# A change to a kernel

A Trainium2 kernel in raw Bass. Each change is traced through the code before it is run; then its result is given, and at the end why.

## The inputs

From the reference program:

~~~python
kernel_name = 'mk_flamingo_gated_d1_seqx_r4_d6f9ee'
~~~

The reference program's inputs, by name, type and shape:

~~~text
x: float32 [16, 100, 512]
ctx_512: float32 [16, 361, 128]
g_xattn: float32 [1]
g_ffn: float32 [1]
L0_xattn_Wq: float32 [512, 512]
L0_xattn_Wkv_expand: float32 [1024, 128]
L0_xattn_Wout: float32 [512, 512]
L0_ffn_router_w: float32 [512, 8]
L0_ffn_gate_w: float32 [8, 512, 1024]
L0_ffn_up_w: float32 [8, 512, 1024]
L0_ffn_down_w: float32 [8, 1024, 512]
~~~

## The kernel

This version passes the check below. Parts that the changes do not touch are left out, as marked.

~~~python
from contextlib import ExitStack
import concourse.bass as bass
from concourse import mybir
F32 = mybir.dt.float32
F32R = mybir.dt.float32r
BF16 = mybir.dt.bfloat16
I32 = mybir.dt.int32
ALU = mybir.AluOpType
ACT = mybir.ActivationFunctionType
AX = mybir.AxisListType
P = 128
BANK = 512
# ... lines 13 to 15 left out
class Signal:
    def __init__(self, sem, per, credit=0):
        self.sem, self.per, self.credit = sem, per, credit
    def after(self, turn, count):
        return turn * self.per + (self.credit + count)
class Chain:
    def __init__(self, eng, sem, per):
        self.eng, self.sem, self.per = eng, sem, per
        self.turn, self.base, self.count = 0, 0, 0
    def begin(self, turn, base):
# ... lines 26 to 35 left out
def flamingo_block(nc, x, ctx, g_xattn, g_ffn, Wq, Wkv, Wout, router_w, gate_w, up_w, down_w, out):
    B, S, H = x.shape
    L = ctx.shape[2]
    E, _, I = gate_w.shape
    HD = 32
    NH = H // HD
    T = B * S
    KC = H // P
    CB = 4
    NCH = B // CB
    CT = CB * S
    HP = P // HD
    NT = CB * KC
# ... lines 49 to 56 left out
    NJ = 4
# ... lines 58 to 65 stand in the diff
    xf = x.rearrange("b s d -> (b s) d")
# ... lines 67 to 70 left out
    x2_rows = nc.dram_tensor("x2_rows", [T, H], F32, kind="Internal").ap()
# ... lines 72 to 74 left out
    with st:
        def sb(name, shape, dt):
            return st.enter_context(nc.sbuf_tensor(name, shape, dt))
        def sem(name):
            return st.enter_context(nc.semaphore(name))
        ident = sb("ident", [P, P], F32)
        eye = sb("eye", [P, P], BF16)
        mask = sb("mask", [P, S], BF16)
        before = sb("before", [P, S], BF16)
        ones = sb("ones", [P, S], BF16)
        rev_e = sb("rev_e", [P, E], F32)
        tanh_x = sb("tanh_x", [P, 1], F32)
# ... lines 87 to 95 left out
        wo_hi = sb("wo_hi", [P, KC, H], F32R)
        wo_lo = sb("wo_lo", [P, KC, H], F32R)
# ... lines 98 to 108 left out
        qT = sb("qT", [P, KC, CT], F32)
        v = sb("v", [P, CB, NH, HD], F32)
# ... lines 111 to 119 stand in the diff
        x1 = sb("x1", [P, CB, XW], F32)
        x2 = sb("x2", [P, CB, H], F32)
# ... lines 122 to 128 left out
        norm1, norm2 = NormBuffers("norm1"), NormBuffers("norm2")
# ... lines 130 to 147 left out
        u_slot = sb("u_slot", [P, 1], I32)
# ... lines 149 to 157 stand in the diff
        idx_now = sb("idx_now", [P, TT], I32)
# ... lines 159 to 167 left out
        h_f = qT[:, 0:2, 0:CAP]
        wq_raw = raw[:, 0, 0:2, :].rearrange("p a b -> p (a b)").rearrange("p (o i) -> p o i", o=KC)
# ... lines 170 to 176 stand in the diff
                self.batches = slice(first, stop)
                self.scale, self.slot_i, self.tok_i = (b[stop - first < CB] for b in (scales, slots, toks))
# ... lines 179 to 186 left out
                self.rank = self.rank_from[first].rearrange("p (i e) -> p i e", e=E)
# ... lines 188 to 196 stand in the diff
        small_loaded = sem("small_loaded")
# ... lines 198 to 201 left out
        w_turned, w_hi_done, w_lo_done = sem("w_turned"), sem("w_hi_done"), sem("w_lo_done")
# ... lines 203 to 209 left out
        x_lo_done = Signal(sem("x_lo_done"), CB)
        cT_ready = Signal(sem("cT_ready"), 1, 1)
        c_hi_done = Signal(sem("c_hi_done"), 1)
# ... lines 213 to 226 stand in the diff
        ao_hi_done = Signal(sem("ao_hi_done"), CB)
        ao_lo_done = Signal(sem("ao_lo_done"), CB)
        y_ready = Signal(sem("y_ready"), CB, 1)
        x1_done = Signal(sem("x1_done"), CB, 2)
        ln2_ready = Signal(sem("ln2_ready"), 1)
        x2_done = Signal(sem("x2_done"), CB)
# ... lines 233 to 238 left out
        hot_done = Signal(sem("hot_done"), 1)
# ... lines 240 to 246 stand in the diff
        wait_passed, pe_wait_passed = sem("wait_passed"), sem("pe_wait_passed")
# ... lines 248 to 270 left out
        CONSTS = 20
# ... lines 272 to 278 stand in the diff
            sp.dma_start(gates[:, 0:1], g_xattn.rearrange("(a b) -> a b", a=1).to_broadcast([P, 1])).then_inc(small_loaded, 16)
            sp.dma_start(gates[:, 1:2], g_ffn.rearrange("(a b) -> a b", a=1).to_broadcast([P, 1])).then_inc(small_loaded, 16)
            sp.dma_start(router[:], router_w.rearrange("(k p) e -> p k e", p=P)).then_inc(small_loaded, 16)
            sp.dma_start(wkv_raw, Wkv.rearrange("(r p) l -> p r l", p=P)).then_inc(wkv_loaded, 16)
            sp.dma_start(wo_raw, Wout.rearrange("(o p) i -> p o i", p=P)).then_inc(wo_loaded, 16)
            def load_chunk(c):
# ... lines 285 to 287 left out
                sp.dma_start(ctx_t[0:S], ctx_chunk[bass.ds(c, 1)].rearrange("c s i d -> (c s) i d")).then_inc(ctx_loaded.sem, 16)
            def load_residual(c, i):
                sp.wait_ge(x1_done.sem, x1_done.after(c, i - 1))
                sp.dma_start(xr[0:S, i % 2, :], xf[bass.ds(c * CT + i * S, S), :]).then_inc(xr_loaded[i % 2].sem, 16)
# ... lines 292 to 301 stand in the diff
                if load_next:
# ... lines 303 to 340 left out
        def _(pool):
# ... lines 342 to 371 left out
                           allow_small_or_imprecise_dtypes=True).then_inc(consts, 1)
# ... lines 373 to 379 stand in the diff
            def normalise(dst, src, ln, i):
                return nc.gpsimd.tensor_scalar(dst[0:S, i, :], src[0:S, i, 0:H], ln.rstd[0:S, i:i + 1],
                                               ln.shift[0:S, i:i + 1], ALU.mult, ALU.add)
            def normalise_tokens(c, i):
                if i == 0:
                    pool.wait_ge(ln1_ready.sem, ln1_ready.after(c, 1))
                    pool.sem_inc(wait_passed, 1)
                normalise(xn, xt, norm1, i).then_inc(xn_done.sem, 1)
# ... lines 388 to 394 stand in the diff
                pool.wait_ge(slots_done.sem, slots_done.after(c, part.number + 1))
                pool.sem_inc(wait_passed, 1)
# ... lines 397 to 402 left out
            def attend(c, first, last):
# ... lines 404 to 406 left out
                for n in range(NT):
# ... lines 408 to 414 stand in the diff
# ... lines 415 to 420 left out
            for i in range(CB):
# ... lines 422 to 429 stand in the diff
            with pool.Fori(0, NCH - 2) as c:
                attend(c + 1, False, False)
            attend(NCH - 1, False, True)
            pool.wait_ge(tok_scattered.sem, tok_scattered.after(NCH - 1, 0))
# ... lines 434 to 462 left out
            def wait_sent(u):
                pool.wait_ge(rows_sent.sem, rows_sent.after(u, 16 * TT))
                pool.sem_inc(unit_sent.sem, 1)
# ... lines 466 to 472 stand in the diff
# ... lines 473 to 499 left out
        def _(act):
            def copy(dst, src):
                return nc.scalar.activation(dst, src, ACT.Copy)
            for s in (exp_done, silu_done, h_hi_done):
                act.sem_inc(s.sem, s.credit)
            def split_weights(n):
# ... lines 506 to 512 stand in the diff
            def split_context(c, bank=misc_b):
                act.wait_ge(cT_ready.sem, cT_ready.after(c, 1))
# ... lines 515 to 525 stand in the diff
            def keep_values(c, i):
                act.wait_ge(v_ready.sem, v_ready.after(c, i + 1))
                copy(v[0:S, i].rearrange("p h d -> p (h d)"), turn_b[i % 2][0:S, :]).then_inc(v_done.sem, 1)
# ... lines 529 to 535 stand in the diff
                     bank[:, 0:KC * S].rearrange("p (k s) -> p k s", k=KC)).then_inc(x2T_copied.sem, 1)
# ... lines 537 to 572 stand in the diff
# ... lines 573 to 582 left out
            for i in range(CB):
                split_token(0, i, first_token_b[i])
# ... lines 585 to 596 stand in the diff
            attend(NCH - 1, False, True)
# ... lines 598 to 642 left out
        def _(dve):
# ... lines 644 to 646 left out
            def lo_part(dst, src, hi):
                return nc.vector.tensor_tensor(dst, src, hi.bitcast(F32), ALU.subtract)
            def norm_step(ln, part, b=slice(0, CB)):
# ... lines 650 to 675 left out
            NORM_STEPS = 16
            for s in (pT_copied, x1_done, rank_used, h_done, h_lo_done, g_lo_done, rows_done, *w_lo):
                dve.sem_inc(s.sem, s.credit)
            def split_weights(n):
# ... lines 680 to 683 left out
                lo_part(lo, weight_b[n][:], hi).then_inc(w_lo_done, 1)
            def stats(c, i):
                if i == 0:
# ... lines 687 to 693 stand in the diff
            def split_context(c, bank=misc_b):
                dve.wait_ge(c_hi_done.sem, c_hi_done.after(c, 1))
                lo_part(c_lo[:], bank[:, 0:CT], c_hi[:]).then_inc(c_lo_done.sem, 1)
# ... lines 697 to 710 stand in the diff
                hi, lo = (gu_hi[:, s, w], gu_lo[:, s, w]) if w < 2 else (dn_hi[:, s], dn_lo[:, s])
                lo_part(lo, raw[:, s, w, :].rearrange("p (k n) -> p k n", k=KC if w < 2 else JC), hi).then_inc(w_lo[w].sem, 1)
            def choose(c, part, k):
# ... lines 714 to 743 left out
            CHOOSE_STEPS = 10
            def place(c, part, k):
# ... lines 746 to 759 left out
                else:
                    dve.sem_inc(rank_used.sem, 1)
            PLACE_STEPS = 6
# ... lines 763 to 777 stand in the diff
# ... lines 778 to 780 left out
                    dve.sem_inc(ln1_ready.sem, 1)
# ... lines 782 to 834 stand in the diff
                elif not first:
# ... lines 836 to 854 left out
            with dve.Fori(0, NCH - 2) as c:
                chain.begin(c + 1, done)
                attend(c + 1, False, False)
# ... lines 858 to 864 stand in the diff
                    choose(NCH - 1, part0, k - 7)
                norm_step(norm2, k, part1.batches)
            dve.wait_ge(x2_done.sem, x2_done.after(NCH - 1, CB // 2))
# ... lines 868 to 960 left out
        def _(pe):
            def three(dst, a, b, first, last):
                nc.tensor.matmul(dst, a[0], b[0], start=first, stop=False)
                nc.tensor.matmul(dst, a[0], b[1], start=False, stop=False)
                return nc.tensor.matmul(dst, a[1], b[0], start=False, stop=last)
# ... lines 966 to 968 left out
            def turn_weights(n):
# ... lines 970 to 974 left out
                elif n == 9:
                    pe.wait_ge(x_lo_done.sem, x_lo_done.after(0, 1))
                for o in range(4):
                    src = (wq_raw[:, o, n * P:(n + 1) * P] if n < 4 else wkv_raw[:, (n - 4) * 4 + o, :] if n < 6 else
# ... lines 979 to 1011 stand in the diff
                    ins = three(bank, (wkv_hi[:, r], wkv_lo[:, r]), (c_hi[:], c_lo[:]), True, True)
                else:
                    pe.wait_ge(x_lo_done.sem, x_lo_done.after(c, CB))
                    for k in range(KC):
                        ins = three(bank, (wq_hi[:, k, r], wq_lo[:, k, r]), (x_hi[:, k, :], x_lo[:, k, :]), k == 0, k == KC - 1)
                ins.then_inc(kq_ready.sem, 1)
            def values(c, i):
                if i < 2:
                    pe.wait_ge(pT_copied.sem, pT_copied.after(c, 0))
                else:
                    pe.wait_ge(v_done.sem, v_done.after(c, i - 1))
# ... lines 1023 to 1038 stand in the diff
                    pe.wait_ge(v_done.sem, v_done.after(c, CB - 1 + n))
                else:
                    pe.wait_ge(pT_copied.sem, pT_copied.after(c, n - 1))
                for h in range(HP):
                    ins = nc.tensor.transpose(turn_b[n % 2][0:S, h * S:(h + 1) * S], pn[0:S, n % DEEP, h, :], ident[0:S, 0:S])
# ... lines 1044 to 1060 stand in the diff
                pe.wait_ge(x2_done.sem, x2_done.after(c, i + 1))
                if bank is misc_b:
                    if i:
                        pe.wait_ge(x2T_copied.sem, x2T_copied.after(c, i))
                    elif last:
                        pe.wait_ge(rank_used.sem, rank_used.after(c, 0))
                    else:
                        pe.wait_ge(c_lo_done.sem, c_lo_done.after(c + 2, 1))
                for k in range(KC):
                    ins = nc.tensor.transpose(bank[:, k * S:(k + 1) * S], x2[0:S, i, k * P:(k + 1) * P], ident[0:S, 0:S])
                ins.then_inc(x2T_ready.sem, 1)
            def route(c):
                pe.wait_ge(x2T_copied.sem, x2T_copied.after(c, CB))
                for k in range(KC):
                    for i in range(CB):
                        ins = nc.tensor.matmul(whole.logits[i * HD:(i + 1) * HD, :], router_wide[:, k, :],
                                               x2T[:, k, i * S:(i + 1) * S], start=k == 0, stop=k == KC - 1,
                                               tile_position=(0, i * HD), skip_group_check=True)
# ... lines 1079 to 1086 left out
            def turn_logits(c):
                pe.wait_ge(ex_t_done.sem, ex_t_done.after(c, 1))
                pe.sem_inc(pe_wait_passed, 1)
                nc.tensor.transpose(whole.turned, ex_t[:], ident[:]).then_inc(ex_ready.sem, 1)
            def rank(c, part):
                pe.wait_ge(hot_done.sem, hot_done.after(c, part.number + 1))
                nc.tensor.matmul(part.rank_from[part.first], before[0:S, :], hot[0:S, part.batches].rearrange("p i e -> p (i e)"),
                                 start=True, stop=False, skip_group_check=True)
                for i in range(part.first, part.stop - 1):
                    nc.tensor.matmul(part.rank_from[i + 1], ones[0:S, :],
                                     hot[0:S, i:i + 1, :].to_broadcast([S, part.stop - 1 - i, E]), start=False, stop=False,
                                     skip_group_check=True)
                for i in range(part.first, part.stop):
                    ins = nc.tensor.matmul(part.total, ones[0:S, :], hot[0:S, i, :], start=False,
                                           stop=i == part.stop - 1, skip_group_check=True)
                ins.then_inc(rank_ready.sem, 1)
            def find(part):
                pe.wait_ge(in_unit_done, part.number + 1)
                for i in range(part.first, part.stop):
                    for t in range(TT):
                        ins = nc.tensor.matmul(found_b[0:TR, t:t + 1], in_unit[0:S, i, t, :], tok_less[0:S, i:i + 1],
                                               start=i == 0 and t == 0, stop=i == CB - 1, skip_group_check=True)
# ... lines 1109 to 1151 stand in the diff
            for i in range(CB):
# ... lines 1153 to 1155 left out
            for t in range(2 * KC):
                keys_or_queries(0, t)
# ... lines 1158 to 1165 stand in the diff
            attend(NCH - 1, False, True)
            pe.wait_ge(rank_used.sem, rank_used.after(NCH - 1, 0))
# ... lines 1168 to 1251 left out
~~~

## The check

Each version is built for the chip and then run in the instruction-level simulator with its race detector on. The run must end, and the outputs must be finite and agree with the reference within bounds. A version can fail by a data race, a semaphore race, a deadlock, NaN or inf, wrong values, a read of memory that it has not written, or a refusal by the build. The simulator fills memory that was never written with NaN and refuses most reads of bytes that still belong to an earlier tile.

## Change 1, to the kernel above

~~~diff
--- before.py
+++ after.py
@@ -58,8 +58,6 @@
     JW = I // NJ
     JC = JW // P
     DEEP = 3
-    SOONER = 2
-    SPARE_FROM = 14
     KEEP = HP + 2
     XW = H + 8
     assert L == P and H == KC * P and CB * S <= BANK and JW * KC == JC * H == 1024
@@ -111,9 +109,9 @@
         pr = sb("pr", [P, 2, HP, S], F32)
         pn = sb("pn", [P, DEEP, HP, S], F32)
         pT = sb("pT", [P, KEEP, HP, S], F32)
-        nmx = sb("nmx", [P, DEEP, HP], F32)
-        tot = sb("tot", [P, DEEP, HP], F32)
-        inv = sb("inv", [P, DEEP, HP], F32)
+        nmx = sb("nmx", [P, HP, KC], F32)
+        tot = sb("tot", [P, HP, KC], F32)
+        inv = sb("inv", [P, HP, KC], F32)
         ao_hi = sb("ao_hi", [P, KC, S], F32R)
         ao_lo = sb("ao_lo", [P, KC, S], F32R)
         xr = sb("xr", [P, 2, H], F32)
@@ -149,9 +147,9 @@
         u_count = sb("u_count", [P, 1], F32)
         more_units = sb("more_units", [P, 1], I32)
         units = sb("units", [1, 2 * UNITS_MAX], I32)
-        staging = sb("staging", [P, max(2 * 3 * 1024, KC * CB * HP * S)], F32)
-        raw = staging[:, 0:2 * 3 * 1024].rearrange("p (s w n) -> p s w n", s=2, w=3)
-        keys_b = staging[:, 0:KC * CB * HP * S].rearrange("p (m i j s) -> p m i j s", m=KC, i=CB, j=HP)
+        staging = sb("staging", [P, 2 * 3 * 1024], F32)
+        raw = staging[:].rearrange("p (s w n) -> p s w n", s=2, w=3)
+        kT = staging[:, 2 * 3 * 1024 - KC * CT:].rearrange("p (m t) -> p m t", m=KC)
         gu_hi = sb("gu_hi", [P, 2, 2, KC, JW], F32R)
         gu_lo = sb("gu_lo", [P, 2, 2, KC, JW], F32R)
         idx_next = sb("idx_next", [P, TT], I32)
@@ -170,7 +168,7 @@
         wo_raw = x2[:]
         wkv_raw = raw[:, 0, 2, :].rearrange("p (r l) -> p r l", l=L)
         banks = [st.enter_context(nc.psum_tensor(f"bank{i}", [P, BANK], F32)) for i in range(8)]
-        score_b, turn_b, out_b, misc_b = banks[0:3], banks[3:5], banks[5:7], banks[7]
+        score_b, turn_b, out_b, misc_b = banks[0:4], banks[4:6], banks[6], banks[7]
         class Part:
             def __init__(self, number, first, stop, bank):
                 self.number, self.first, self.stop, self.count = number, first, stop, stop - first
@@ -188,9 +186,8 @@
         whole = Part(0, 0, CB, misc_b)
         last_parts = Part(0, 0, CB // 2, misc_b), Part(1, CB // 2, CB, turn_b[1])
         weight_b = banks[0:6] + banks[4:8]
-        first_token_b, first_context_b = (banks[7], banks[0], banks[2], banks[3]), banks[6]
-        token_b = misc_b, out_b[1], misc_b, out_b[1]
-        last_row_b, found_b = banks[0:4], out_b[0]
+        first_token_b, first_context_b = (banks[7], *banks[1:4]), banks[6]
+        last_row_b, found_b = banks[0:4], turn_b[0]
         in_unit = pT[:].rearrange("p a j s -> p (a j s)")[:, 0:CB * CAP].rearrange("p (i t q) -> p i t q", i=CB, t=TT)
         gate_b, up_b, y_b, xT_b = banks[0:2], banks[2:4], banks[4:6], banks[6:8]
         wq_loaded, wo_loaded, wkv_loaded = sem("wq_loaded"), sem("wo_loaded"), sem("wkv_loaded")
@@ -213,14 +210,13 @@
         c_lo_done = Signal(sem("c_lo_done"), 1)
         kq_ready = Signal(sem("kq_ready"), 2 * KC)
         kq_done = Signal(sem("kq_done"), 2 * KC)
-        keys_zeroed = sem("keys_zeroed")
         v_ready = Signal(sem("v_ready"), CB)
         v_done = Signal(sem("v_done"), CB)
-        s_ready = Signal(sem("s_ready"), NT)
+        s_ready = Signal(sem("s_ready"), CB)
         max_done = Signal(sem("max_done"), NT)
-        exp_done = Signal(sem("exp_done"), NT, DEEP)
+        exp_done = Signal(sem("exp_done"), NT, HP)
         inv_done = Signal(sem("inv_done"), NT)
-        probs = Signal(sem("probs"), NT, DEEP)
+        probs = Signal(sem("probs"), NT, HP)
         pT_ready = Signal(sem("pT_ready"), NT, DEEP)
         pT_copied = Signal(sem("pT_copied"), NT, NT)
         o_ready = Signal(sem("o_ready"), CB, 1)
@@ -240,7 +236,8 @@
         rank_ready = Signal(sem("rank_ready"), 1)
         rank_used = Signal(sem("rank_used"), 1, 2)
         slots_done = Signal(sem("slots_done"), 1)
-        rows_stored = Signal(sem("rows_stored"), 32, 16)
+        x1_stored = Signal(sem("x1_stored"), 16, 16)
+        x2_stored = Signal(sem("x2_stored"), 16, 16)
         tok_scattered = Signal(sem("tok_scattered"), 16 * (CB + 1), 16 * 3)
         dve_chain = sem("dve_chain")
         rows_known = sem("rows_known")
@@ -272,7 +269,8 @@
         block = st.enter_context(nc.Block())
         @block.sync
         def _(sp):
-            sp.sem_inc(rows_stored.sem, rows_stored.credit)
+            sp.sem_inc(x1_stored.sem, x1_stored.credit)
+            sp.sem_inc(x2_stored.sem, x2_stored.credit)
             sp.dma_start(xt[0:S], x_chunk[0]).then_inc(xt_loaded.sem, 16)
             sp.dma_start(ctx_t[0:S], ctx_chunk[0]).then_inc(ctx_loaded.sem, 16)
             sp.dma_start(wq_raw, Wq.rearrange("(o p) i -> p o i", p=P)).then_inc(wq_loaded, 16)
@@ -292,10 +290,10 @@
             def store_x1(c):
                 sp.wait_ge(x1_done.sem, x1_done.after(c, CB))
                 sp.dma_start(x1_rows[bass.ds(c * CT, CT), 0:H].rearrange("(i s) d -> s i d", s=S), x1[0:S, :, 0:H]
-                             ).then_inc(rows_stored.sem, 16)
+                             ).then_inc(x1_stored.sem, 16)
             def store_x2(c):
                 sp.wait_ge(x2_done.sem, x2_done.after(c, CB))
-                sp.dma_start(x2_rows[bass.ds(c * CT, CT), :].rearrange("(i s) d -> s i d", s=S), x2[0:S]).then_inc(rows_stored.sem, 16)
+                sp.dma_start(x2_rows[bass.ds(c * CT, CT), :].rearrange("(i s) d -> s i d", s=S), x2[0:S]).then_inc(x2_stored.sem, 16)
             def rows_of_chunk(c, load_next):
                 for i in range(2, CB):
                     load_residual(c, i)
@@ -373,7 +371,6 @@
             nc.gpsimd.iota(first_rows[:, 0:1], [[0, 1]], base=0, channel_multiplier=1).then_inc(consts, 1)
             nc.gpsimd.iota(first_rows[:, 1:2], [[0, 1]], base=0, channel_multiplier=SLOTS).then_inc(consts, 1)
             pool.wait_ge(consts, CONSTS)
-            nc.gpsimd.memset(staging[:, 3 * 1024:], 0.0).then_inc(keys_zeroed, 1)
             nc.gpsimd.dma_start(token_table.rearrange("(p n) o -> p (n o)", p=P), empty[:]).then_inc(tok_scattered.sem, 16)
             nc.gpsimd.dma_start(unit_table[0:E, :], first_rows[:]).then_inc(tok_scattered.sem, 16)
             nc.gpsimd.dma_start(unit_table[E:UNITS_MAX, :], first_rows[0:UNITS_MAX - E, :]).then_inc(tok_scattered.sem, 16)
@@ -388,7 +385,7 @@
             def normalise_rows(c, i):
                 if i == 0:
                     pool.wait_ge(ln2_ready.sem, ln2_ready.after(c, 1))
-                    pool.wait_ge(rows_stored.sem, rows_stored.after(c, 0))
+                    pool.wait_ge(x2_stored.sem, x2_stored.after(c, 0))
                     pool.sem_inc(wait_passed, 1)
                 normalise(x2, x1, norm2, i).then_inc(x2_done.sem, 1)
             def scatter_tokens(c, part):
@@ -408,7 +405,7 @@
                     pool.wait_ge(inv_done.sem, inv_done.after(c, n + 1))
                     pool.wait_ge(pT_ready.sem, pT_ready.after(c, n + 1 - DEEP))
                     nc.gpsimd.tensor_tensor(pn[0:S, n % DEEP], pr[0:S, n % 2],
-                                            inv[0:S, n % DEEP].unsqueeze(2).to_broadcast([S, HP, S]),
+                                            inv[0:S, n % HP].unsqueeze(2).to_broadcast([S, HP, S]),
                                             ALU.mult).then_inc(probs.sem, 1)
                     if 4 <= n < 4 + CB and not first:
                         normalise_rows(c - 1, n - 4)
@@ -422,8 +419,6 @@
                 normalise_tokens(0, i)
             pool.wait_ge(small_loaded, 48)
             nc.gpsimd.tensor_copy(router_wide[:, :, 0:E], router[:]).then_inc(router_widened, 1)
-            pool.wait_ge(w_turned, 6)
-            nc.gpsimd.memset(staging[:, 0:3 * 1024], 0.0).then_inc(keys_zeroed, 1)
             nc.gpsimd.memset(x1[:], 0.0).then_inc(x1_cleared, 1)
             pool.wait_ge(tok_scattered.sem, tok_scattered.after(0, 0))
             attend(0, True, False)
@@ -466,7 +461,8 @@
             def first_slot(u):
                 return pool.value_load(units[0:1, bass.ds(u * 2 + 1, 1)], min_val=0, max_val=slot_max)
             slot_max = E * SLOTS - CAP
-            pool.wait_ge(rows_stored.sem, rows_stored.after(NCH, 0))
+            pool.wait_ge(x1_stored.sem, x1_stored.after(NCH, 0))
+            pool.wait_ge(x2_stored.sem, x2_stored.after(NCH, 0))
             pool.wait_ge(first_known, 1)
             pool.sem_inc(wait_passed, 1)
             gather_tokens(0)
@@ -506,7 +502,7 @@
                 act.wait_ge(w_turned, n + 1)
                 dst = wq_hi[:, n, :] if n < KC else wkv_hi[:, (n - 4) * 512:(n - 3) * 512] if n < 6 else wo_hi[:, n - 6, :]
                 copy(dst, weight_b[n][:]).then_inc(w_hi_done, 1)
-            def split_token(c, i, bank):
+            def split_token(c, i, bank=misc_b):
                 act.wait_ge(xT_ready.sem, xT_ready.after(c, i + 1))
                 copy(x_hi[:, :, i * S:(i + 1) * S],
                      bank[:, 0:KC * S].rearrange("p (k s) -> p k s", k=KC)).then_inc(x_hi_done.sem, 1)
@@ -515,11 +511,9 @@
                 copy(c_hi[:], bank[:, 0:CT]).then_inc(c_hi_done.sem, 1)
             def keep(c, t):
                 act.wait_ge(kq_ready.sem, kq_ready.after(c, t + 1))
-                m, bank = t // 2, score_b[(NT + t) % DEEP]
+                m, bank = t // 2, score_b[t % HP]
                 if t % 2 == 0:
-                    for j in range(HP):
-                        r = slice(j * HD, (j + 1) * HD)
-                        ins = copy(keys_b[r, m, :, j, :], bank[r, 0:CT].rearrange("p (i s) -> p i s", i=CB))
+                    ins = copy(kT[:, m, :], bank[:, 0:CT])
                 else:
                     ins = nc.scalar.activation(qT[:, m, :], bank[:, 0:CT], ACT.Copy, scale=SCALE)
                 ins.then_inc(kq_done.sem, 1)
@@ -529,7 +523,7 @@
             def split_output(c, i):
                 act.wait_ge(o_ready.sem, o_ready.after(c, i + 1))
                 act.wait_ge(y_ready.sem, y_ready.after(c, i))
-                copy(ao_hi[:], out_b[i % 2][:, 0:KC * S].rearrange("p (k s) -> p k s", k=KC)).then_inc(ao_hi_done.sem, 1)
+                copy(ao_hi[:], out_b[:, 0:KC * S].rearrange("p (k s) -> p k s", k=KC)).then_inc(ao_hi_done.sem, 1)
             def keep_normed(c, i, bank=misc_b):
                 act.wait_ge(x2T_ready.sem, x2T_ready.after(c, i + 1))
                 copy(x2T[:, :, i * S:(i + 1) * S],
@@ -537,36 +531,38 @@
             def exp_logits(c):
                 act.wait_ge(logits_ready.sem, logits_ready.after(c, 1))
                 nc.scalar.activation(ex_t[:], whole.logits, ACT.Exp, scale=-1.0).then_inc(ex_t_done.sem, 1)
+            def exponentials(c, n):
+                act.wait_ge(max_done.sem, max_done.after(c, n + 1))
+                act.wait_ge(probs.sem, probs.after(c, n - 2 + 1))
+                for h in range(KC):
+                    ins = nc.scalar.activation(pr[0:S, n % 2, h, :], score_b[n % HP][0:S, h * S:(h + 1) * S], ACT.Exp,
+                                               bias=nmx[0:S, n % HP, h:h + 1],
+                                               accum_out=tot[0:S, n % HP, h:h + 1])
+                ins.then_inc(exp_done.sem, 1)
             def attend(c, first, last):
-                sooner = SOONER if last else 0
-                for n in range(NT + 1):
-                    if n < NT:
-                        act.wait_ge(max_done.sem, max_done.after(c, n + 1))
-                        act.wait_ge(probs.sem, probs.after(c, n - 2 + 1))
-                        for h in range(HP):
-                            ins = nc.scalar.activation(pr[0:S, n % 2, h, :], score_b[n % DEEP][0:S, h * S:(h + 1) * S], ACT.Exp,
-                                                       bias=nmx[0:S, n % DEEP, h:h + 1],
-                                                       accum_out=tot[0:S, n % DEEP, h:h + 1])
-                        ins.then_inc(exp_done.sem, 1)
-                    if n < CB - 1:
-                        keep_values(c, n + 1)
-                    if n >= 8 and n % HP == 0:
-                        split_output(c, n // HP - 2)
-                    if 2 <= n < 2 + CB and not last:
-                        split_token(c + 1, n - 2, token_b[n - 2])
-                    if n == 2 + CB and not last:
+                for n in range(NT):
+                    i, r = n // HP, n % HP
+                    exponentials(c, n)
+                    if n == 0:
+                        keep_values(c, CB - 1)
+                    if r == 0 and i:
+                        split_output(c, i - 1)
+                    if 1 <= n < 1 + CB and not last:
+                        split_token(c + 1, n - 1)
+                    if n == 8 and not last:
                         split_context(c + 1)
-                    if 8 - sooner <= n < 8 - sooner + CB and not first:
-                        keep_normed(c - 1, n - 8 + sooner)
-                    if n == 14 - sooner and not first:
+                    if 8 <= n < 8 + CB and not first:
+                        keep_normed(c - 1, n - 8)
+                    if n == 13 and not first:
                         exp_logits(c - 1)
                 for t in range(2 * KC):
+                    if not last:
+                        keep(c + 1, t)
                     if t == KC:
                         split_output(c, CB - 1)
-                    if not last:
-                        keep(c + 1, t)
                 if not last:
-                    keep_values(c + 1, 0)
+                    for i in range(CB - 1):
+                        keep_values(c + 1, i)
             def split(u, j, w):
                 s = j % 2
                 act.wait_ge(raw_loaded[w][s].sem, raw_loaded[w][s].after(u, 16 * (j // 2 + 1)))
@@ -585,12 +581,12 @@
             act.wait_ge(small_loaded, 48)
             nc.scalar.activation(tanh_x[:], gates[:, 0:1], ACT.Tanh).then_inc(tanh_done, 1)
             nc.scalar.activation(tanh_f[:], gates[:, 1:2], ACT.Tanh).then_inc(tanh_done, 1)
-            act.wait_ge(keys_zeroed, 2)
             for t in range(2 * KC):
                 keep(0, t)
                 if t % 2 == 1:
                     split_weights(6 + t // 2)
-            keep_values(0, 0)
+            for i in range(CB - 1):
+                keep_values(0, i)
             attend(0, True, False)
             with act.Fori(0, NCH - 2) as c:
                 attend(c + 1, False, False)
@@ -687,7 +683,7 @@
                     dve.wait_ge(xt_loaded.sem, xt_loaded.after(c, 16))
                     dve.wait_ge(xn_done.sem, xn_done.after(c, 0))
                 link(nc.vector.bn_stats(norm1.bn[0:S, i, :], xt[0:S, i, :]))
-            def split_token(c, i, bank):
+            def split_token(c, i, bank=misc_b):
                 dve.wait_ge(x_hi_done.sem, x_hi_done.after(c, i + 1))
                 lo_part(x_lo[:, :, i * S:(i + 1) * S], bank[:, 0:KC * S].rearrange("p (k s) -> p k s", k=KC),
                         x_hi[:, :, i * S:(i + 1) * S]).then_inc(x_lo_done.sem, 1)
@@ -697,14 +693,16 @@
             def residual(c, i):
                 dve.wait_ge(y_ready.sem, y_ready.after(c, i + 1))
                 dve.wait_ge(xr_loaded[i % 2].sem, xr_loaded[i % 2].after(c, 16 * (i // 2 + 1)))
-                dve.wait_ge(rows_stored.sem, rows_stored.after(c, 0))
-                nc.vector.scalar_tensor_tensor(out=x1[0:S, i, 0:H], in0=out_b[i % 2][0:S, :], scalar=tanh_x[0:S, 0:1],
+                dve.wait_ge(x1_stored.sem, x1_stored.after(c, 0))
+                if i == 0:
+                    dve.wait_ge(x2_done.sem, x2_done.after(c, 0))
+                nc.vector.scalar_tensor_tensor(out=x1[0:S, i, 0:H], in0=out_b[0:S, :], scalar=tanh_x[0:S, 0:1],
                                                in1=xr[0:S, i % 2, :], op0=ALU.mult, op1=ALU.add).then_inc(x1_done.sem, 1)
                 dve.wait_ge(x1_done.sem, x1_done.after(c, i + 1))
                 link(nc.vector.bn_stats(norm2.bn[0:S, i, :], x1[0:S, i, 0:H]))
             def low_output(c, i):
                 dve.wait_ge(ao_hi_done.sem, ao_hi_done.after(c, i + 1))
-                lo_part(ao_lo[:], out_b[i % 2][:, 0:KC * S].rearrange("p (k s) -> p k s", k=KC), ao_hi[:]).then_inc(ao_lo_done.sem, 1)
+                lo_part(ao_lo[:], out_b[:, 0:KC * S].rearrange("p (k s) -> p k s", k=KC), ao_hi[:]).then_inc(ao_lo_done.sem, 1)
             def split(u, j, w):
                 s = j % 2
                 dve.wait_ge(w_hi[w].sem, w_hi[w].after(u, j + 1))
@@ -763,15 +761,30 @@
             def settled(step, c, part, k):
                 chain.settle()
                 step(c, part, k)
-            def spare(c, k):
-                if k < CHOOSE_STEPS:
-                    settled(choose, c, whole, k)
-            NORM_SPLIT = 4
             def first_rows_norm(c, begin, end):
                 for part in range(begin, end):
                     if part % 2 == 1 and part // 2 < PLACE_STEPS:
                         place(c - 1, whole, part // 2)
                     norm_step(norm2, part, last_parts[0].batches)
+            def row_max(c, n):
+                if n % HP == 0:
+                    dve.wait_ge(s_ready.sem, s_ready.after(c, n // HP + 1))
+                nc.vector.tensor_reduce(nmx[0:S, n % HP], score_b[n % HP][0:S, 0:KC * S].rearrange("p (h s) -> p h s", h=KC),
+                                        AX.X, ALU.max, negate=True).then_inc(max_done.sem, 1)
+            def inverse(c, n):
+                dve.wait_ge(exp_done.sem, exp_done.after(c, n + 1))
+                dve.wait_ge(probs.sem, probs.after(c, n + 1 - HP))
+                nc.vector.reciprocal(inv[0:S, n % HP], tot[0:S, n % HP]).then_inc(inv_done.sem, 1)
+            def keep_turned(c, n):
+                dve.wait_ge(pT_ready.sem, pT_ready.after(c, n + 1))
+                dve.wait_ge(o_ready.sem, o_ready.after(c, (n - KEEP) // HP + 1 if n >= KEEP else 0))
+                nc.vector.tensor_copy(pT[0:S, n % KEEP], turn_b[n % 2][0:S, 0:KC * S].rearrange("p (h s) -> p h s", h=KC)
+                                      ).then_inc(pT_copied.sem, 1)
+            def rows_norm(c, begin, end):
+                for part in range(begin, end):
+                    norm_step(norm2, part)
+                if end == NORM_STEPS:
+                    dve.sem_inc(ln2_ready.sem, 1)
             def attend(c, first, last):
                 if not last:
                     for i in range(CB):
@@ -782,53 +795,57 @@
                 if first:
                     for n in range(6, 10):
                         split_weights(n)
-                if not first:
-                    residual(c - 1, CB - 1)
-                for n in range(NT + 4):
-                    if 2 <= n < NT + 2:
-                        m = n - 2
-                        dve.wait_ge(exp_done.sem, exp_done.after(c, m + 1))
-                        dve.wait_ge(probs.sem, probs.after(c, m + 1 - DEEP))
-                        nc.vector.reciprocal(inv[0:S, m % DEEP], tot[0:S, m % DEEP]).then_inc(inv_done.sem, 1)
-                    if last and n >= SPARE_FROM:
-                        spare(c - 1, 3 * (n - SPARE_FROM))
-                    if n < NT:
-                        b = n % DEEP
-                        dve.wait_ge(s_ready.sem, s_ready.after(c, n + 1))
-                        dve.wait_ge(exp_done.sem, exp_done.after(c, n + 1 - DEEP))
-                        nc.vector.tensor_reduce(nmx[0:S, b], score_b[b][0:S, 0:HP * S].rearrange("p (h s) -> p h s", h=HP),
-                                                AX.X, ALU.max, negate=True).then_inc(max_done.sem, 1)
-                    if last and n >= SPARE_FROM:
-                        spare(c - 1, 3 * (n - SPARE_FROM) + 1)
-                    if 3 <= n < NT + 3:
-                        m = n - 3
-                        dve.wait_ge(pT_ready.sem, pT_ready.after(c, m + 1))
-                        dve.wait_ge(o_ready.sem, o_ready.after(c, (m - KEEP) // HP + 1 if m >= KEEP else 0))
-                        nc.vector.tensor_copy(pT[0:S, m % KEEP], turn_b[m % 2][0:S, 0:HP * S].rearrange("p (h s) -> p h s", h=HP)
-                                              ).then_inc(pT_copied.sem, 1)
-                    if last and n >= SPARE_FROM:
-                        spare(c - 1, 3 * (n - SPARE_FROM) + 2)
-                    if n in (9, 13, 17):
-                        low_output(c, n // HP - 2)
-                    if n == 19 and last:
-                        first_rows_norm(c, 0, NORM_SPLIT)
-                    if n in (12, 17, 19):
-                        residual(c, (n - 11) // HP)
-                    if n < 4 and not first:
-                        for part in range(n * 4, n * 4 + 4):
-                            norm_step(norm2, part)
-                        if n == 3:
-                            dve.sem_inc(ln2_ready.sem, 1)
-                    if 4 <= n < 4 + CB and not last:
-                        split_token(c + 1, n - 4, token_b[n - 4])
-                    if n == 4 + CB and not last:
+                for i in range(CB):
+                    n = HP * i
+                    row_max(c, n)
+                    if i:
+                        keep_turned(c, n - 1)
+                    row_max(c, n + 1)
+                    if i == 1 and not first:
+                        rows_norm(c - 1, 12, NORM_STEPS)
+                    row_max(c, n + 2)
+                    inverse(c, n)
+                    row_max(c, n + 3)
+                    if i == 0 and not first:
+                        residual(c - 1, CB - 1)
+                    if i:
+                        low_output(c, i - 1)
+                    inverse(c, n + 1)
+                    keep_turned(c, n)
+                    if i == 0 and not first:
+                        rows_norm(c - 1, 0, 4)
+                    if i < 2 and not last:
+                        split_token(c + 1, 2 * i)
+                    if i == 2 and not last:
                         split_context(c + 1)
-                    if n == 17 and not first and not last:
-                        for k in range(CHOOSE_STEPS):
+                    inverse(c, n + 2)
+                    keep_turned(c, n + 1)
+                    if i == 0 and not first:
+                        rows_norm(c - 1, 4, 8)
+                    if i < 2 and not last:
+                        split_token(c + 1, 2 * i + 1)
+                    inverse(c, n + 3)
+                    if i == CB - 1 and last:
+                        residual(c, i - 1)
+                        for k in range(5):
                             settled(choose, c - 1, whole, k)
+                    keep_turned(c, n + 2)
+                    if i == 0 and not first:
+                        rows_norm(c - 1, 8, 12)
+                    if i and not (i == CB - 1 and last):
+                        residual(c, i - 1)
+                if last:
+                    for k in range(5, CHOOSE_STEPS):
+                        settled(choose, c - 1, whole, k)
+                keep_turned(c, NT - 1)
+                if not first and not last:
+                    for k in range(CHOOSE_STEPS):
+                        settled(choose, c - 1, whole, k)
+                if last:
+                    first_rows_norm(c, 0, 4)
                 low_output(c, CB - 1)
                 if last:
-                    first_rows_norm(c, NORM_SPLIT, NORM_STEPS)
+                    first_rows_norm(c, 4, NORM_STEPS)
                     dve.sem_inc(ln2_ready.sem, 1)
                     split(0, 0, 0)
                     residual(c, CB - 1)
@@ -858,7 +875,7 @@
                 assert chain.count == PER_CHUNK, chain.count
             chain.begin(NCH - 1, done)
             attend(NCH - 1, False, True)
-            dve.wait_ge(rows_stored.sem, rows_stored.after(NCH - 1, 0))
+            dve.wait_ge(x2_stored.sem, x2_stored.after(NCH - 1, 0))
             part0, part1 = last_parts
             for k in range(NORM_STEPS):
                 if 7 <= k < 15:
@@ -979,33 +996,31 @@
                            wo_raw[:, o, (n - 6) * P:(n - 5) * P])
                     ins = nc.tensor.transpose(weight_b[n][:, o * P:(o + 1) * P], src, ident[:])
                 ins.then_inc(w_turned, 1)
-            def turn_chunk(c, i, bank, first):
+            def turn_chunk(c, i, bank=misc_b, first=False):
                 pe.wait_ge(xn_done.sem, xn_done.after(c, i + 1))
                 if first:
                     if i:
-                        pe.wait_ge(w_lo_done, i if i == 1 else i + 1)
+                        pe.wait_ge(w_lo_done, i + 1)
                 elif i == 0:
                     pe.wait_ge(rank_used.sem, rank_used.after(c - 2, 0))
-                elif i == 1:
-                    pe.wait_ge(x1_done.sem, x1_done.after(c - 1, 0))
                 else:
-                    pe.wait_ge(x_lo_done.sem, x_lo_done.after(c, i - 1))
+                    pe.wait_ge(x_lo_done.sem, x_lo_done.after(c, i))
                 for k in range(KC):
                     ins = nc.tensor.transpose(bank[:, k * S:(k + 1) * S], xn[0:S, i, k * P:(k + 1) * P], ident[0:S, 0:S])
                 ins.then_inc(xT_ready.sem, 1)
             def turn_context(c, bank=misc_b):
                 pe.wait_ge(ctx_loaded.sem, ctx_loaded.after(c, 16))
                 if bank is misc_b:
-                    pe.wait_ge(x_lo_done.sem, x_lo_done.after(c, CB - 1))
+                    pe.wait_ge(x_lo_done.sem, x_lo_done.after(c, CB))
                 for i in range(CB):
                     ins = nc.tensor.transpose(bank[:, i * S:(i + 1) * S], ctx_t[0:S, i, :], ident[0:S, 0:S])
                 ins.then_inc(cT_ready.sem, 1)
             def keys_or_queries(c, t):
-                m, bank = t // 2, score_b[(NT + t) % DEEP][:, 0:CT]
-                if t < DEEP:
-                    pe.wait_ge(exp_done.sem, exp_done.after(c - 1, NT + t - DEEP + 1))
+                m, bank = t // 2, score_b[t % HP][:, 0:CT]
+                if t < HP:
+                    pe.wait_ge(exp_done.sem, exp_done.after(c - 1, NT + t - HP + 1))
                 else:
-                    pe.wait_ge(kq_done.sem, kq_done.after(c, t - DEEP + 1))
+                    pe.wait_ge(kq_done.sem, kq_done.after(c, t - HP + 1))
                 r = slice(m * P, (m + 1) * P)
                 if t % 2 == 0:
                     pe.wait_ge(c_lo_done.sem, c_lo_done.after(c, 1))
@@ -1023,16 +1038,22 @@
                 r = slice(i * S, (i + 1) * S)
                 three(turn_b[i % 2][0:S, :], (c_hi[:, r], c_lo[:, r]), (wkv_hi[:, H:2 * H], wkv_lo[:, H:2 * H]),
                       True, True).then_inc(v_ready.sem, 1)
-            def scores(c, n):
-                i, m, b = n // KC, n % KC, n % DEEP
+            def mask_scores(c, n):
+                i, r = n // HP, n % HP
                 if n == 0:
                     pe.wait_ge(kq_done.sem, kq_done.after(c, 2 * KC))
-                if n >= DEEP:
-                    pe.wait_ge(exp_done.sem, exp_done.after(c, n - DEEP + 1))
-                nc.tensor.matmul(score_b[b][0:S, 0:HP * S], eye[0:S, 0:S], mask[0:S].unsqueeze(1).to_broadcast([S, HP, S]),
-                                 start=True, stop=False)
-                nc.tensor.matmul(score_b[b][0:S, 0:HP * S], qT[:, m, i * S:(i + 1) * S],
-                                 keys_b[:, m, i].rearrange("p j s -> p (j s)"), start=False, stop=True).then_inc(s_ready.sem, 1)
+                elif i:
+                    pe.wait_ge(exp_done.sem, exp_done.after(c, n - HP + 1))
+                nc.tensor.matmul(score_b[r][0:S, 0:KC * S], eye[0:S, 0:S], mask[0:S].unsqueeze(1).to_broadcast([S, KC, S]),
+                                 start=True, stop=False, skip_group_check=True)
+            def scores(c, i):
+                t = slice(i * S, (i + 1) * S)
+                for m in range(KC):
+                    for r in range(HP):
+                        p = slice(r * HD, (r + 1) * HD)
+                        ins = nc.tensor.matmul(score_b[r][0:S, m * S:(m + 1) * S], qT[p, m, t], kT[p, m, t], start=False,
+                                               stop=m == KC - 1, tile_position=(r * HD, 0), skip_group_check=True)
+                ins.then_inc(s_ready.sem, 1)
             def turn_probs(c, n):
                 pe.wait_ge(probs.sem, probs.after(c, n + 1))
                 if n < 2:
@@ -1044,17 +1065,17 @@
                 ins.then_inc(pT_ready.sem, 1)
             def weigh(c, i):
                 pe.wait_ge(pT_copied.sem, pT_copied.after(c, HP * (i + 1)))
-                pe.wait_ge(x1_done.sem, x1_done.after(c, i - 1))
+                pe.wait_ge(x1_done.sem, x1_done.after(c, i))
                 for m in range(KC):
                     for j in range(HP):
-                        ins = nc.tensor.matmul(out_b[i % 2][j * HD:(j + 1) * HD, m * S:(m + 1) * S], v[0:S, i, m * HP + j, :],
-                                               pT[0:S, (i * KC + m) % KEEP, j, :], start=True, stop=True,
+                        ins = nc.tensor.matmul(out_b[j * HD:(j + 1) * HD, m * S:(m + 1) * S], v[0:S, i, m * HP + j, :],
+                                               pT[0:S, (i * HP + j) % KEEP, m, :], start=True, stop=True,
                                                tile_position=(0, j * HD))
                 ins.then_inc(o_ready.sem, 1)
             def project(c, i):
                 pe.wait_ge(ao_lo_done.sem, ao_lo_done.after(c, i + 1))
                 for k in range(KC):
-                    ins = three(out_b[i % 2][0:S, :], (ao_hi[:, k, :], ao_lo[:, k, :]), (wo_hi[:, k, :], wo_lo[:, k, :]),
+                    ins = three(out_b[0:S, :], (ao_hi[:, k, :], ao_lo[:, k, :]), (wo_hi[:, k, :], wo_lo[:, k, :]),
                                 k == 0, k == KC - 1)
                 ins.then_inc(y_ready.sem, 1)
             def turn_normed(c, i, last, bank=misc_b):
@@ -1109,43 +1130,78 @@
                 if part.stop == CB:
                     ins.then_inc(found, 1)
             def attend(c, first, last):
-                sooner = SOONER if last else 0
-                for n in range(DEEP):
-                    scores(c, n)
-                    if n:
-                        values(c, n)
-                for n in range(NT + 4):
-                    if n + DEEP < NT:
-                        scores(c, n + DEEP)
-                    if n == 0:
-                        values(c, CB - 1)
-                    if n == 1 and first:
-                        pe.wait_ge(w_lo_done, 10)
-                    if 1 <= n < 1 + CB and not last:
-                        turn_chunk(c + 1, n - 1, token_b[n - 1], False)
-                    if n == 1 + CB and not last:
+                for n in range(HP):
+                    mask_scores(c, n)
+                scores(c, 0)
+                if not first:
+                    project(c - 1, CB - 1)
+                values(c, CB - 1)
+                if first:
+                    pe.wait_ge(w_lo_done, 10)
+                if not last:
+                    turn_chunk(c + 1, 0)
+                for i in range(CB):
+                    n = HP * i
+                    if i:
+                        turn_probs(c, n - 1)
+                    if i == 1 and not last:
+                        turn_chunk(c + 1, 2)
+                    if i == 2 and not last:
                         turn_context(c + 1)
-                    if 7 - sooner <= n < 7 - sooner + CB and not first:
-                        turn_normed(c - 1, n - 7 + sooner, last)
-                    if n < NT:
-                        turn_probs(c, n)
-                    if n == 9 and not last:
+                    if i == 2 and not first:
+                        turn_normed(c - 1, 0, last)
+                    if i:
+                        weigh(c, i - 1)
+                    if i == 1 and not last:
+                        turn_chunk(c + 1, 3)
+                    if i == 2 and not first:
+                        turn_normed(c - 1, 1, last)
+                    if i == CB - 1 and not last:
                         pe.wait_ge(x_lo_done.sem, x_lo_done.after(c + 1, CB))
-                    if n >= 5 and n % HP == 1:
-                        weigh(c, n // HP - 1)
-                    if n in (8, 12, 16, 18 if last else 19):
-                        project(c, n // HP - 2 if n < NT + 2 else CB - 1)
-                    if n == 11 - sooner and not first:
+                        keys_or_queries(c + 1, 0)
+                    turn_probs(c, n)
+                    if i < CB - 1:
+                        mask_scores(c, n + 4)
+                    if i == 0 and not last:
+                        turn_chunk(c + 1, 1)
+                    if i == 2 and not first:
+                        turn_normed(c - 1, 2, last)
+                    if i:
+                        project(c, i - 1)
+                    if i == CB - 1 and not first:
                         route(c - 1)
-                    if n == 13 - sooner and not first:
-                        turn_logits(c - 1)
-                    if n == 17 - sooner and not first:
-                        rank(c - 1, whole)
-                    if n >= 13 and not last:
-                        for t in range(n - 13, n - 12) if n < NT + 3 else range(6, 2 * KC):
-                            keys_or_queries(c + 1, t)
+                    if i == CB - 1 and not last:
+                        keys_or_queries(c + 1, 1)
+                    turn_probs(c, n + 1)
+                    if i == 2 and not first:
+                        turn_normed(c - 1, 3, last)
+                    if i < CB - 1:
+                        mask_scores(c, n + 5)
+                    else:
+                        if not last:
+                            keys_or_queries(c + 1, 2)
+                        if not first:
+                            turn_logits(c - 1)
+                    turn_probs(c, n + 2)
+                    if i < CB - 1:
+                        mask_scores(c, n + 6)
+                        mask_scores(c, n + 7)
+                        scores(c, i + 1)
                 if not last:
-                    values(c + 1, 0)
+                    keys_or_queries(c + 1, 3)
+                turn_probs(c, NT - 1)
+                if not last:
+                    keys_or_queries(c + 1, 4)
+                if not first:
+                    rank(c - 1, whole)
+                weigh(c, CB - 1)
+                if not last:
+                    for t in range(5, 2 * KC):
+                        keys_or_queries(c + 1, t)
+                    for i in range(CB - 1):
+                        values(c + 1, i)
+                else:
+                    project(c, CB - 1)
             for n in range(6):
                 turn_weights(n)
             turn_context(0, first_context_b)
@@ -1158,8 +1214,9 @@
                 if t == 0:
                     for n in range(6, 10):
                         turn_weights(n)
-            values(0, 0)
-            pe.wait_ge(w_lo_done, 7)
+            for i in range(CB - 1):
+                pe.wait_ge(w_lo_done, 7 + i % 2)
+                values(0, i)
             attend(0, True, False)
             with pe.Fori(0, NCH - 2) as c:
                 attend(c + 1, False, False)
~~~

### Trace

1. The diff, hunk by hunk.
- Constants: `SOONER`, `SPARE_FROM` go.
- `nmx`, `tot`, `inv` get four slots.
- `staging` is 6144 wide; `kT` is its tail, and the zero-filled `keys_b` goes.
- Banks: `score_b` 0-3, `turn_b` 4-5, `out_b` 6, misc 7; `token_b` goes, `first_token_b` is 7,1,2,3, and `found_b` is bank 4.
- Signals: `keys_zeroed` goes; `s_ready` is per CB; `exp_done` and `probs` have credit HP; `rows_stored` splits into `x1_stored` and `x2_stored`.
- SP and Pool: the store signals, the `inv` slot, the memsets.
- ACT: tokens from misc, one copy for keys, a new `attend` order.
- DVE: helpers `row_max`, `inverse`, `keep_turned`, `rows_norm`; a new `attend` order.
- PE: `turn_chunk` waits, bank rotation by four, `mask_scores` plus row-tiled `scores`, `weigh` indexing, a new `attend` order, and `values` 0..2 ahead of time.

2. Sizes. `H == KC * P` and `JC * H == 1024` with `JW * KC` equal to it; `HP = 128 // 32 = 4`. The new `nmx [P, HP, KC]` is reduced over `[S, KC, S]`, and ACT loops `h in range(KC)` over a `pr` of HP slots. Do KC and HP agree? In the passing code wq uses `n < 4` alongside `n < KC`. KC = 4, so NT = 16 either way.

3. `kT` against the raw weights. `kT` starts at 6144 - 16·S. With `CB * S <= 512`, S is at most 128, so the start is 4096 or later. `wq_raw` and `wkv_raw` are in slot 0, columns 0..3071, so there is no overlap at start-up. The expert loads into slot 1 have their waits in lines left out; nothing is concluded there.

4. Are unwritten keys read now that the memset is gone? `keep` copies all of `kT[:, m, :]` and `scores` reads `kT[p, m, t]` after `kq_done.after(c, 2 * KC)`. All bytes are written. Closed.

5. Head mapping. `scores` puts rows r·32.. of chunk m in bank r, columns m·S: head m·4+r. `pr`, `pn` and `pT` slot n = 4i+r hold index m. `weigh` pairs `v[..., m * HP + j, :]` with `pT[0:S, (i * HP + j) % KEEP, m, :]`: the same head. Closed.

6. Row tiles. The four row positions of `scores` write banks 0, 1, 2 and 3, so two different score row tiles never share a bank, which is the condition the Trainium skill's PSUM page sets for concurrent TensorE writes. The mask matmul precedes them in the same bank with a tile of S rows from 0. Whether the simulator counts that pair as overlapping is not shown; this stays a minor open risk.

7. Start-up banks. Token i at banks 1,2,3 waits `w_lo_done` 2,3,4, so weights 1,2,3 have been read out. Keys t = 0..3 wait `exp_done.after(-1, 13..16)` = -16+4+13..16 = 1..4, met by credit 4. `values(0, i)` for i = 0,1,2 uses banks 4,5,4 and waits 7,8,7, covering weights 6 and 7; i = 2 also waits `v_done.after(0, 1)`. Closed.

8. `nmx` reuse without the old `exp_done` wait in `row_max`: `mask_scores(n)` waits `exp_done.after(c, n - HP + 1)` before `scores` raises `s_ready`, and `row_max` waits `s_ready`. For row 0, `kq_done` comes after all exponentials of the previous chunk. Closed.

9. Now the PE order in `attend(0, True, False)`, from row 0. Four masks, `scores(0, 0)`, `values(0, 3)`, `w_lo_done` 10, then `turn_chunk(1, 0)`. Then `turn_probs(0)`, mask 4, `turn_chunk(1, 1)`, `turn_probs(1)`, mask 5, `turn_probs(2)`, masks 6 and 7, `scores(0, 1)`.
Row 1: `turn_probs(3)`, `turn_chunk(1, 2)`, `weigh(0, 0)`, `turn_chunk(1, 3)`, and only then `turn_probs(c, n)` with n = 4.

10. DVE order in the same chunk. Row 0: `row_max` 0,1,2, `inverse` 0, `row_max` 3, `inverse` 1, `keep_turned(0)`, `split_token(1, 0)`, `inverse` 2, `keep_turned(1)`, `split_token(1, 1)`, `inverse` 3, `keep_turned(2)`.
Row 1: `row_max` 4, `keep_turned(3)`, `row_max` 5 and 6, `inverse` 4, `row_max` 7, `low_output(0, 0)`, `inverse` 5, `keep_turned(c, n)` with n = 4, then `split_token(c + 1, 2 * i)` = token 2.

11. Do the shared misc-bank waits fit both orders?
`turn_chunk(1, 1)` waits `x_lo_done.after(1, 1)` = 5: four from chunk 0 plus token 0. DVE reaches token 0 after `keep_turned(0)`, and PE has already issued `turn_probs(0)`. Fine.
`turn_chunk(1, 2)` waits 6: token 1 follows `keep_turned(1)`, and `turn_probs(1)` is already issued. Fine.
`turn_chunk(1, 3)` waits 7, which is token 2's `x_lo_done`. Token 2 on DVE stands behind `keep_turned(4)`.

12. `keep_turned(4)` waits `pT_ready.after(0, 5)` = 3 + 5 = 8. The credit gives 3, and `turn_probs` 0..3 give 4, so the value is 7. The eighth increment is `turn_probs(4)`, which PE issues after `turn_chunk(1, 3)`. Could another increment supply either value? `x_lo_done` rises in DVE's `split_token` calls; chunk 0 supplies CB = 4, which its own `x_lo_done.after(c, CB)` waits need, and chunk 1 has supplied two. `pT_ready` otherwise rises only in `turn_probs`, and its credit is already in `after`. Neither arrives.

13. Is the path into this point free, so that the cycle is reached? `keep_turned(3)` needs `turn_probs(3)`, issued. `weigh(0, 0)` needs `pT_copied` for 0..3, given by `keep_turned(3)`. ACT runs exponential 4 and then `split_output(0)`, so `low_output(0, 0)` is served. ACT then waits in `split_token(1, 3)` for `xT_ready` of token 3, blocked too. PE stops at `x_lo_done` 7 and DVE at `pT_ready` 8, each needing the other's later instruction. The passing code used two token banks and waited `x_lo_done.after(c, i - 1)`, so it asked for one token fewer here.

14. Remaining places. `out_b` as one bank: `weigh(c, i)` waits `x1_done.after(c, i)`, which is residual i-1 read out; closed. Store signals: per 16, credit 16, one store per chunk; `x1_stored.after(c, 0)` is 16c+16, the previous chunk's store; closed. `pT` reuse at n = 6 needs `weigh(c, 0)`, issued earlier; closed.

15. Weighing. The cycle of steps 11 to 13 follows from printed waits, is met in the first `attend`, and holds on any schedule, since both engines take their instructions in program order. The mask row-tile question is only possible. The forecast is that the run stops with PE and DVE waiting on each other.

Verdict before the run: it deadlocks (chance of passing: 4 in 100).

### Result

The version deadlocked.

~~~text
DeadlockException: Deadlock detected!
simulate(): machine quiescent with 14 timeline(s) still parked — deadlock:
  Core 0: ACT waits for PE, PE waits for DVE, DVE waits for ACT.
  The program has branches, so an instruction said to be still to come may never run.
  Core 0: ACT is stuck at I-965 (Activation, kernel.py:498): xT_ready (Sem117) is 7 and must be >= 8. PE I-3331 (Matmult, kernel.py:1009) would add 1, but comes 3 instructions after I-3328, where PE is stuck; 4 more instructions would add to it.
  Core 0: PE is stuck at I-3328 (Matmult, kernel.py:1009): x_lo_done (Sem119) is 6 and must be >= 7. DVE I-1843 (TensorTensor, kernel.py:644) would add 1, but comes 4 instructions after I-1837, where DVE is stuck; 5 more instructions would add to it.
  Core 0: DVE is stuck at I-1837 (EventSemaphore, just before kernel.py:777): exp_done (Sem129) is 9 and must be >= 10. ACT I-971 (Activation, kernel.py:538) would add 1, but comes 5 instructions after I-965, where ACT is stuck; 42 more instructions would add to it.
  Core 0: PL is st
~~~

## Trying a fix

The message corrects the DVE end of steps 11 to 13. PE in `turn_chunk(1, 3)` needs `x_lo_done` 7, token 2. DVE stops earlier, in `inverse(0, 5)`: `exp_done` is 9, credit 4 plus five, and must be 10. ACT would run exponential 5 after `split_token(1, 3)`, which needs `xT_ready` 8 from PE. The Pool line is cut. Token 2 must precede `inverse(0, 5)` and `keep_turned(4)`; after `low_output(0, 0)` its inputs are served. Moving only PE's turn would leave the ACT cycle. The same slip waits in row 2 of middle chunks: `turn_normed(c - 1, 0)` needs `split_context(c + 1)`, which stands behind `keep_turned(8)`, and ACT's behind `weigh(c, 1)`. Both the context split and this turn must move.

~~~diff
--- before.py
+++ after.py
@@ -811,12 +811,14 @@
                     if i:
                         low_output(c, i - 1)
+                    if i == 1 and not last:
+                        split_token(c + 1, 2)
+                    if i == 2 and not last:
+                        split_context(c + 1)
                     inverse(c, n + 1)
                     keep_turned(c, n)
                     if i == 0 and not first:
                         rows_norm(c - 1, 0, 4)
-                    if i < 2 and not last:
-                        split_token(c + 1, 2 * i)
-                    if i == 2 and not last:
-                        split_context(c + 1)
+                    if i == 0 and not last:
+                        split_token(c + 1, 0)
                     inverse(c, n + 2)
                     keep_turned(c, n + 1)
@@ -1149,8 +1151,8 @@
                     if i == 2 and not last:
                         turn_context(c + 1)
+                    if i:
+                        weigh(c, i - 1)
                     if i == 2 and not first:
                         turn_normed(c - 1, 0, last)
-                    if i:
-                        weigh(c, i - 1)
                     if i == 1 and not last:
                         turn_chunk(c + 1, 3)
~~~

Token 2 then needs only exponentials up to 4 and `weigh(0, 0)`, all ahead of the blocked instructions. The context split needs only exponential 8 and `weigh(c, 1)`, so `turn_normed` finds `c_lo_done` raised. No count or wait changes, and the misc bank keeps its order of users. What remains open is in left-out lines: the expert loads over `kT`, the SP order, and bank reuse after the last chunk. These keep the forecast moderately favourable. Chance of passing: 72 in 100.

The patched version passed the check.

The run bears out the reordering, which cures the fault: no wait changed. Two statements are too strong. "Token 2 must precede" and "must move" name one choice, since ACT's `split_token` and `keep_normed` could be moved later instead, if PE's `turn_chunk(1, 3)` and its first `turn_normed` calls also moved behind `turn_probs(4)` and `turn_probs(8)`. Moving only ACT's copies would leave the rings of PE and DVE. It gives up some freedom: `inverse(c, n + 1)` now follows the split. The row 2 ring was read from the code, as no run stopped there; the patched version was not run on a chip.

## Why change 1 failed

The deciding rule comes from the code: each engine works through its own stream in order, so waits that close a ring never end. A second ring of two engines lay behind the reported one, on the same token: `keep_turned(4)` before it on DVE, and `turn_chunk(1, 3)` before `turn_probs(4)` on PE. The row 2 ring follows the same rule.

Before the change two banks took turns for the tokens, so `turn_chunk` asked only for the token two back. DVE's copies also trailed by three: `keep_turned`'s work in iteration n was for m = n - 3, so the context split at n = 8 had only `turn_probs` up to 5 ahead of it.

A chip would hang too; the Trainium skill's page on debugging hangs lists unsatisfiable semaphore waits as a cause. Not run there.

The trace in hindsight. The outcome was right, but the ring named is not the one reported.

Step 13 says "DVE at `pT_ready` 8", but DVE stops before `keep_turned(4)`. The step saw ACT blocked on token 3 but not that exponential 5 stands behind it. Step 15's "PE and DVE waiting on each other" should be ACT on PE, PE on DVE, DVE on ACT.

The PE half, steps 9 and 11, decided it. The PE and DVE ring of steps 11 and 12 is real in the code but is not reached.

The trace walked the first `attend` only. Its step 14, "Remaining places", did not follow `turn_normed` against `split_context` in the middle chunks.

Step 3 left the expert loads open, because their waits are in lines left out. Step 6's doubt stays open for the chip: the patched version leaves those matmuls unchanged.

To carry over. When a hand-off between engines loses a buffer, or an engine's order changes, each wait that this touches has to be followed through every engine's new order, including a third engine that only copies and the chunks after the first, and each engine's first unmet wait recorded before a ring is named.
